# A change to a kernel

A Trainium2 kernel in Tile. Each change is traced through the code before it is run; then its result is given, and at the end why.

## The inputs

From the reference program:

~~~python
kernel_name = 'mk_flamingo_gated_d1_seqx_r4_4e5f4d'
~~~

The reference program's inputs, by name, type and shape:

~~~text
x: float32 [8, 256, 512]
ctx_2048: float32 [8, 256, 512]
mask_BxS2_bk0: bool [8, 256]
g_xattn: float32 [1]
g_ffn: float32 [1]
L0_ffn_w_router: float32 [8, 512]
L0_ffn_w_gate: float32 [8, 192, 512]
L0_ffn_w_up: float32 [8, 192, 512]
L0_ffn_w_down: float32 [8, 512, 192]
~~~

## The kernel

This version passes the check below.

~~~python
import math
from contextlib import ExitStack
import concourse.bass as bass
import concourse.tile as tile
from concourse import mybir
from concourse.masks import make_identity
from concourse._compat import with_exitstack
FP = mybir.dt.float32
I32 = mybir.dt.int32
U32 = mybir.dt.uint32
AF = mybir.ActivationFunctionType
ALU = mybir.AluOpType
AX = mybir.AxisListType
PSUM = bass.MemoryType.PSUM
DRAM = bass.MemoryType.DRAM
PE, DVE, ACT, POOL, SP = (getattr(mybir.EngineType, n) for n in ("PE", "DVE", "Activation", "Pool", "SP"))
P = 128
B, S, D, M = 8, 256, 512, 256
E, I = 8, 192
T = B * S
TT = S // P
NT = T // P
HC = D // P
MC = M // P
IH = I // 2
LT = T // P
LS = 4
NS = LS * E
ND = 2 * (LT - LS)
NQ = NS + ND
EARLY = 4
CV = 64
NP = B // 2
N0 = 4
E1 = E + 1
LG, NM, DW, RS, R2 = D, D + E, D + E1, D + E1 + 1, D + E1 + 2
XU = D + E1 + 3
XW = D + 64
EPS = 1e-5
SC = 1.0 / math.sqrt(D)
BIG = 1e30
@with_exitstack
def gated_xattn_moe(ctx: ExitStack, tc: tile.TileContext, x, xT, ctxn, ctxT, mask, maskT, g_x, g_f, wr, wgu, wd, out):
    nc = tc.nc
    const = ctx.enter_context(tc.tile_pool(name="const", bufs=1))
    wp = ctx.enter_context(tc.tile_pool(name="w", bufs=1))
    xp = ctx.enter_context(tc.tile_pool(name="x", bufs=1))
    cp = ctx.enter_context(tc.tile_pool(name="ctx", bufs=3))
    wk = ctx.enter_context(tc.tile_pool(name="work", bufs=1))
    sm_ = ctx.enter_context(tc.tile_pool(name="small", bufs=4))
    rt = ctx.enter_context(tc.tile_pool(name="route", bufs=1))
    ps = ctx.enter_context(tc.tile_pool(name="ps", bufs=8, space=PSUM))
    dr = ctx.enter_context(tc.tile_pool(name="dr", bufs=1, space=DRAM))
    apart = []
    def make(pool, size, tag, bufs, shape, name):
        if not apart:
            return pool.tile(shape, FP, tag=tag, bufs=bufs, name=name)
        key = "bank" if tag == "ps" else name.split("_")[0]
        if key not in apart[0]:
            apart[0][key] = pool.tile([P, size], FP, tag=tag, bufs=bufs, name=name)
        n = math.prod(shape[1:])
        v = apart[0][key][0:shape[0], 0:n]
        return v if len(shape) == 2 else v.rearrange("p (a b) -> p a b", a=shape[1])
    def row(shape, name):
        return make(wk, 512, "row", 12, shape, name)
    def half(shape, name):
        return make(wk, 256, "half", 8, shape, name)
    def chunks(shape, name):
        return make(wk, 512, "xT", 4, shape, name)
    def bank(shape, name):
        return make(ps, 512, "ps", 8, shape, name)
    ident = const.tile([P, P], FP, name="ident")
    make_identity(nc, ident)
    ones = const.tile([P, P], FP, name="ones")
    nc.gpsimd.memset(ones, 1.0)
    expo = const.tile([P, 1], FP, name="expo")
    nc.gpsimd.memset(expo, -0.5)
    warm = const.tile([P, 1], FP, name="warm")
    nc.scalar.activation(warm, expo, AF.Exp)
    slot = const.tile([P, CV], FP, name="slot")
    nc.gpsimd.iota(slot, pattern=[[1, CV]], base=0, channel_multiplier=0, allow_small_or_imprecise_dtypes=True)
    mval = const.tile([P, MC, P], FP, name="mval")
    nc.gpsimd.memset(mval, 0.0)
    nc.gpsimd.iota(mval[:, :, 0], pattern=[[P, MC]], base=0, channel_multiplier=1, allow_small_or_imprecise_dtypes=True)
    mk0 = const.tile([P, B, MC], FP, name="mk0")
    nc.gpsimd.memset(mk0, 0.0)
    goff = const.tile([P, NP], FP, name="goff")
    for h in range(2):
        nc.gpsimd.iota(goff[h * CV:(h + 1) * CV, :], pattern=[[2 * M, NP]], base=h * M, channel_multiplier=0,
                       allow_small_or_imprecise_dtypes=True)
    below = const.tile([P, P], FP, name="below")
    nc.gpsimd.affine_select(out=below, in_=ones, pattern=[[1, P]], compare_op=ALU.is_gt, fill=0.0,
                            base=0, channel_multiplier=-1)
    busy = const.tile([P, D], FP, name="busy")
    nc.gpsimd.memset(busy, 0.0)
    mk8 = const.tile([P, B, MC], maskT.dtype, name="mk8")
    nc.sync.dma_start(out=mk8, in_=maskT)
    xall = xp.tile([P, NT, D], FP, name="xall")
    xs = [xall[:, i, :] for i in range(NT)]
    xTs = []
    def load_x(lo, hi):
        nc.sync.dma_start(out=xall[:, lo:hi, :], in_=x[lo * P:hi * P, :].rearrange("(i p) d -> p i d", p=P))
    def load_batch(b):
        t = cp.tile([P, HC, S], FP, tag="xT", bufs=3, name=f"xT_{b}")
        nc.sync.dma_start(out=t, in_=xT[b])
        xTs.append(t)
    wr_sb = wp.tile([P, HC, E], FP, name="wr_sb")
    nc.sync.dma_start(out=wr_sb, in_=wr)
    gates = const.tile([P, 2], FP, name="gates")
    nc.sync.dma_start(out=gates[:, 0:1], in_=g_x.unsqueeze(0).broadcast_to([P, 1]))
    nc.sync.dma_start(out=gates[:, 1:2], in_=g_f.unsqueeze(0).broadcast_to([P, 1]))
    load_x(0, TT)
    load_batch(0)
    load_batch(1)
    tg = const.tile([P, 2], FP, name="tg")
    wrc = wp.tile([P, HC, P], FP, name="wrc")
    GU, DN = HC * 2 * I, 2 * D
    wgu_sb = wp.tile([P, E * GU], FP, name="wgu_sb")
    wd_sb = wp.tile([IH, E * DN], FP, name="wd_sb")
    def load_half(n):
        e, part = divmod(n, 2)
        if part == 0:
            nc.sync.dma_start(out=wgu_sb[:, e * GU:(e + 1) * GU], in_=wgu[:, e * GU:(e + 1) * GU])
        else:
            nc.sync.dma_start(out=wd_sb[:, e * DN:(e + 1) * DN], in_=wd[:, e * DN:(e + 1) * DN])
    xc_d = dr.tile([T + 1, XW], FP, name="xc_d")
    mx = rt.tile([P, NT, 8], FP, name="mx")
    ix = rt.tile([P, NT, 8], U32, name="ix")
    table = bank([P, P], "table")
    ecol = const.tile([P, 4, E], FP, name="ecol")
    lbase = const.tile([1, E], FP, name="lbase")
    ltile = const.tile([P, E], FP, name="ltile")
    lfull = const.tile([1, E], FP, name="lfull")
    bump = const.tile([1, E], FP, name="bump")
    pick = const.tile([P, NS], FP, name="pick")
    cols = const.tile([P, P], FP, name="cols")
    idt = const.tile([P, NT, 2], FP, name="idt")
    prow = const.tile([P, 1], FP, name="prow")
    spare = const.tile([P, NQ], FP, name="spare")
    rowe = const.tile([P, E], FP, name="rowe")
    qplace = const.tile([P, ND], FP, name="qplace")
    zero = const.tile([1, XW], FP, name="zero")
    xadd = const.tile([P, NT, E1], FP, name="xadd")
    prs = [[const.tile([P, 2, CV], FP, name=f"pr_{h}_{t}") for t in range(TT)] for h in range(2)]
    xrs = [wk.tile([P, TT, XW], FP, name=f"xr_{k}") for k in range(4)]
    marks = [rt.tile([P, P], FP, name=f"mark_{k}") for k in range(2)]
    sofar = [rt.tile([P, P], FP, name=f"sofar_{k}") for k in range(2)]
    cTs = [cp.tile([P, HC, P + E1], FP, name=f"cT_{k}", bufs=1) for k in range(2)]
    KEEP = {}
    spacer = const.tile([1, 1], FP, name="spacer")
    def stats(src, nm):
        st = sm_.tile([P, 6], FP, tag="st", name=f"st_{nm}")
        nc.vector.bn_stats(st, src)
        mv = sm_.tile([P, 2], FP, tag="mv", name=f"mv_{nm}")
        nc.vector.bn_aggr(mv, st)
        return mv
    def turned(src, nm):
        pt = bank([P, HC, P], f"pt_{nm}")
        for c in range(HC):
            nc.tensor.transpose(pt[:, c, :], src[:, c * P:(c + 1) * P], ident)
        dst = chunks([P, HC, P], f"xT_{nm}")
        nc.scalar.copy(dst, pt)
        return dst
    cnt = rt.tile([P, B], FP, name="cnt")
    vgt = rt.tile([P, B], FP, name="vgt")
    hide = rt.tile([P, B, CV], FP, name="hide")
    vcol = rt.tile([P, NP], FP, name="vcol")
    nvcol = rt.tile([P, NP], FP, name="nvcol")
    many = rt.tile([1, 1], I32, name="many")
    few = rt.tile([P, 1], FP, name="few")
    gid = rt.tile([P, NP], U32, name="gid")
    mpos = rt.tile([P, B, MC], FP, name="mpos")
    cns = [cp.tile([P, D], FP, name=f"cn_{p}", tag="cn", bufs=NP) for p in range(NP)]
    cws = {}
    pidx = bank([P, P + NP], "pidx")
    def m_find():
        mkf = rt.tile([P, B, MC], FP, name="mkf")
        nc.vector.tensor_copy(mkf, mk8)
        nc.vector.tensor_copy(mk0[:, :, 1], mkf[:, :, 0])
        nc.vector.tensor_scalar(mpos, mkf, -1000.0, 1000.0, ALU.mult, ALU.add)
        pm, pn = bank([P, B, MC], "pm"), bank([P, B, MC], "pn")
        nc.tensor.matmul(pm, lhsT=below, rhs=mkf, start=True, stop=False)
        nc.tensor.matmul(pm, lhsT=ones, rhs=mk0, start=False, stop=True)
        nc.tensor.matmul(pn, lhsT=ones, rhs=mkf, start=True, stop=True)
        nc.vector.tensor_tensor(mpos, mpos, pm, ALU.add)
        KEEP["pn"] = pn
    def m_hot(p):
        oh = sm_.tile([P, MC, 2, CV], FP, tag="oh", bufs=2, name=f"oh_{p}")
        nc.vector.tensor_tensor(oh, slot.unsqueeze(1).unsqueeze(1).broadcast_to([P, MC, 2, CV]),
                                mpos.rearrange("p (n h) c -> p n c h", h=2)[:, p].unsqueeze(3).broadcast_to([P, MC, 2, CV]),
                                ALU.is_equal)
        KEEP["oh", p] = oh
    def m_pick(p):
        n, oh = P if p else 1, KEEP.pop(("oh", p))
        for c in range(MC):
            nc.tensor.matmul(pidx[:, p:p + n], lhsT=oh[:, c].rearrange("p h v -> p (h v)"), rhs=mval[:, c, 0:n],
                             start=(c == 0), stop=(c == MC - 1))
    def m_fetch(p):
        nc.vector.tensor_tensor(gid[:, p:p + 1], pidx[:, p:p + 1], goff[:, p:p + 1], ALU.add)
        nc.gpsimd.indirect_dma_start(out=cns[p], out_offset=None, in_=ctxn.rearrange("b m d -> (b m) d"),
                                     in_offset=bass.IndirectOffsetOnAxis(ap=gid[:, p:p + 1], axis=0))
    def m_count():
        nc.vector.tensor_reduce(cnt, KEEP.pop("pn"), AX.X, ALU.add)
        most = rt.tile([P, 1], FP, name="most")
        nc.vector.tensor_reduce(most, cnt, AX.X, ALU.max)
        nc.vector.tensor_copy(many, most[0:1, :])
        KEEP["most"] = most
    def m_gates():
        nc.vector.tensor_scalar(few, KEEP["most"], float(CV), None, ALU.is_le)
        nc.vector.tensor_scalar(vgt, cnt, 1.0, few, ALU.min, ALU.mult)
        nc.vector.tensor_scalar(vgt, vgt, tg[:, 0:1], None, ALU.mult)
        pairs = vgt.rearrange("p (n h) -> p h n", h=2)
        for h in range(2):
            nc.vector.tensor_copy(vcol[h * CV:(h + 1) * CV, :], pairs[h * CV:(h + 1) * CV, h, :])
        nc.vector.tensor_scalar(nvcol, vcol, -1.0, None, ALU.mult)
    def r_centre():
        pw = bank([P, HC, E], "pw")
        nc.tensor.matmul(pw, lhsT=ones, rhs=wr_sb, start=True, stop=True)
        wm = rt.tile([P, E], FP, name="wm")
        nc.vector.tensor_reduce(wm, pw.rearrange("p c e -> p e c"), AX.X, ALU.add)
        nc.vector.scalar_tensor_tensor(wrc[:, :, 0:E], wm.unsqueeze(1).broadcast_to([P, HC, E]), -1.0 / D, wr_sb,
                                       ALU.mult, ALU.add)
        for t in cTs:
            nc.gpsimd.tensor_copy(t[:, :, P:P + E1], wrc[:, :, 0:E1])
    def m_mean(p):
        if p:
            KEEP["cmv", p] = stats(cns[p], f"c{p}")
        else:
            whole, total = row([P, D], "whole"), sm_.tile([P, 1], FP, name="total")
            nc.scalar.activation(whole, cns[p], AF.Copy, scale=1.0 / D, accum_out=total)
            KEEP["cmv", p] = total
    def m_centre(p):
        g = row([P, D], f"cc_{p}")
        nc.scalar.activation(g, cns[p], AF.Identity, bias=KEEP["cmv", p][:, 0:1], scale=-1.0)
        KEEP["cc", p] = g
    def m_turn(p):
        g = KEEP.pop(("cc", p))
        pt = bank([P, HC, P], f"pt_c{p}")
        for c in range(HC):
            nc.tensor.transpose(pt[:, c, :], g[:, c * P:(c + 1) * P], ident)
        nc.scalar.copy(cTs[p % 2][:, :, 0:P], pt)
    def m_route(p):
        pc = bank([P, P], f"pc_{p}")
        for c in range(HC):
            nc.tensor.matmul(pc, lhsT=cTs[p % 2][:, c, 0:P], rhs=wrc[:, c, :], start=(c == 0), stop=(c == HC - 1))
        cws[p] = sm_.tile([P, P], FP, tag="cw", bufs=2, name=f"cw_{p}")
        nc.scalar.activation(cws[p], pc, AF.Copy, scale=nvcol[:, p:p + 1])
        nc.scalar.activation(cws[p][:, E:E1], KEEP.pop(("cmv", p))[:, 0:1], AF.Copy, scale=nvcol[:, p:p + 1])
        nc.scalar.activation(cns[p], cns[p], AF.Copy, scale=vcol[:, p:p + 1])
    def m_hide(b):
        nc.gpsimd.tensor_scalar(hide[:, b, :], slot, cnt[:, b:b + 1], BIG, ALU.is_ge, ALU.mult)
    def long_way():
        cT = wgu_sb[:, 0:HC * M].rearrange("p (c m) -> p c m", c=HC)
        cn = wgu_sb[:, HC * M:HC * M + MC * D].rearrange("p (c d) -> p c d", c=MC)
        mk = rt.tile([P, M], mask.dtype, name="mk")
        one = {k: rt.tile([P, n], FP, name=k) for k, n in
               (("l_st", 6), ("l_mv", 2), ("l_rs", 1), ("l_vg", 1), ("l_nmx", 1), ("l_den", 1), ("l_ng", 1))}
        mv, rs, vg, nmx, den, ng = (one[k] for k in ("l_mv", "l_rs", "l_vg", "l_nmx", "l_den", "l_ng"))
        load_x(TT, NT)
        for b in range(B):
            nc.gpsimd.dma_start(out=mk, in_=mask[b:b + 1, :].broadcast_to([P, M]))
            nc.gpsimd.dma_start(out=cT, in_=ctxT[b])
            nc.gpsimd.dma_start(out=cn, in_=ctxn[b].rearrange("(c p) d -> p c d", p=P))
            neg = half([P, M], "ln")
            nc.vector.tensor_scalar(neg, mk, -1.0, BIG, ALU.add, ALU.mult)
            nc.vector.tensor_reduce(vg, mk, AX.X, ALU.max)
            nc.vector.tensor_mul(vg, vg, tg[:, 0:1])
            for i in range(b * TT, (b + 1) * TT):
                nc.vector.bn_stats(one["l_st"], xs[i])
                nc.vector.bn_aggr(mv, one["l_st"])
                nc.gpsimd.tensor_scalar(mv[:, 1:2], mv[:, 1:2], EPS, None, ALU.add)
                nc.gpsimd.tensor_tensor(rs, mv[:, 1:2], expo, ALU.pow)
                nc.gpsimd.tensor_tensor(ng, mv[:, 0:1], rs, ALU.mult)
                nc.gpsimd.tensor_scalar(ng, ng, -1.0, None, ALU.mult)
                xa = row([P, D], "lx")
                nc.scalar.activation(xa, xs[i], AF.Identity, bias=ng, scale=rs)
                xaT = turned(xa, "l")
                psc = bank([P, M], "psc_l")
                for c in range(HC):
                    nc.tensor.matmul(psc, lhsT=xaT[:, c, :], rhs=cT[:, c, :], start=(c == 0), stop=(c == HC - 1))
                sc = half([P, M], "ls")
                nc.vector.tensor_tensor_reduce(sc, psc, neg, -SC, BIG, ALU.add, ALU.min, nmx)
                pr = half([P, M], "lp")
                nc.scalar.activation(pr, sc, AF.Exp, bias=nmx, scale=-1.0, accum_out=den)
                nc.vector.reciprocal(den, den)
                nc.gpsimd.tensor_tensor(den, den, vg, ALU.mult)
                ppt = bank([P, MC, P], "ppt_l")
                for c in range(MC):
                    nc.tensor.transpose(ppt[:, c, :], pr[:, c * P:(c + 1) * P], ident)
                prT = half([P, MC, P], "lt")
                nc.scalar.copy(prT, ppt)
                pav = bank([P, D], "pav_l")
                for c in range(MC):
                    nc.tensor.matmul(pav, lhsT=prT[:, c, :], rhs=cn[:, c, :], start=(c == 0), stop=(c == MC - 1))
                more = row([P, D], "lm")
                nc.scalar.activation(more, pav, AF.Copy, scale=den)
                nc.vector.tensor_add(xs[i], xs[i], more)
                moreT = turned(more, "l")
                plg = bank([P, E1], "plg_l")
                for c in range(HC):
                    nc.tensor.matmul(plg, lhsT=moreT[:, c, :], rhs=wrc[:, c, 0:E1], start=(c == 0), stop=(c == HC - 1))
                nc.scalar.copy(xadd[:, i, :], plg)
    def a_stats(i):
        if i % 2 == 0:
            KEEP["mv", i // 2] = sm_.tile([P, 2, 2], FP, tag="mvp", bufs=3, name=f"mvp_{i}")
        st = sm_.tile([P, 6], FP, tag="st", name=f"st_{i}")
        nc.vector.bn_stats(st, xs[i])
        nc.vector.bn_aggr(KEEP["mv", i // 2][:, i % 2, :], st)
    def a_scale(k):
        var = KEEP.pop(("mv", k))[:, :, 1]
        nc.gpsimd.tensor_scalar(var, var, float(D), D * EPS, ALU.mult, ALU.add)
        rs = sm_.tile([P, 2], FP, tag="rs", bufs=3, name=f"rs_{k}")
        nc.gpsimd.tensor_tensor(rs, var, expo.broadcast_to([P, 2]), ALU.pow)
        KEEP["rs", k] = rs
    def a_scores(i):
        b, t = divmod(i, TT)
        p, h = divmod(b, 2)
        both = bank([P, P + E1], f"psc_{i}")
        for c in range(HC):
            nc.tensor.matmul(both, lhsT=xTs[b][:, c, t * P:(t + 1) * P], rhs=cTs[p % 2][:, c, :],
                             start=(c == 0), stop=(c == HC - 1))
        sc = sm_.tile([P, CV], FP, tag="sc", bufs=2, name=f"sc_{i}")
        top = sm_.tile([P, 1], FP, tag="top", name=f"top_{i}")
        nc.vector.tensor_tensor_reduce(sc, both[:, h * CV:(h + 1) * CV], hide[:, b, :],
                                       KEEP["rs", i // 2][:, i % 2:i % 2 + 1], 10 * BIG, ALU.add, ALU.min, top)
        den = sm_.tile([P, 1], FP, tag="den", name=f"den_{i}")
        nc.scalar.activation(prs[h][t][:, h, :], sc, AF.Exp, bias=top, scale=-1.0, accum_out=den)
        xw = sm_.tile([P, E1], FP, tag="xw", name=f"xw_{i}")
        nc.vector.tensor_add(xw, both[:, P:P + E1], xadd[:, i, :])
        KEEP["den", i], KEEP["xw", i] = den, xw
    def a_probs(i):
        b, t = divmod(i, TT)
        r = sm_.tile([P, 1], FP, tag="r", name=f"r_{i}")
        nc.vector.reciprocal(r, KEEP.pop(("den", i)))
        ppt = bank([P, 2 * P], f"ppt_{i}")
        nc.tensor.transpose(ppt[:, 0:P], prs[b % 2][t].rearrange("p h v -> p (h v)"), ident)
        prT = half([P, P], f"prT_{i}")
        nc.scalar.copy(prT, ppt[:, 0:P])
        KEEP["prT", i], KEEP["r", i], KEEP["ppt", i] = prT, r, ppt
    def a_values(i):
        p, k, t = i // TT // 2, i // 2, i % 2
        if t == 0:
            KEEP["xr", k] = xrs[k % 4]
        lg = KEEP["xr", k][:, t, LG:LG + E1]
        prT, r, pcw = KEEP.pop(("prT", i)), KEEP.pop(("r", i)), KEEP.pop(("ppt", i))[:, P:2 * P]
        nc.tensor.matmul(pcw, lhsT=prT, rhs=cws[p], start=True, stop=True, skip_group_check=True)
        pav = bank([P, D], f"pav_{i}")
        nc.tensor.matmul(pav, lhsT=prT, rhs=cns[p], start=True, stop=True)
        nc.vector.scalar_tensor_tensor(lg, pcw[:, 0:E1], r, KEEP.pop(("xw", i)), ALU.mult, ALU.add)
        nc.vector.max(mx[:, i, :], lg[:, 0:E])
        nc.vector.max_index(ix[:, i, :], mx[:, i, :], lg[:, 0:E])
        if i == NT - 1:
            f_mark(k)
        nc.vector.scalar_tensor_tensor(xs[i], pav, r, xs[i], ALU.mult, ALU.add)
    def f_centre(i):
        xr = KEEP["xr", i // 2][:, i % 2, :]
        nc.scalar.activation(xr[:, 0:D], xs[i], AF.Identity, bias=xr[:, NM:NM + 1])
    def f_square(i):
        xr = KEEP["xr", i // 2][:, i % 2, :]
        if i % 2 == 0:
            KEEP["ve", i // 2] = sm_.tile([P, 2], FP, tag="ve", bufs=3, name=f"ve_{i}")
        square = row([P, D], f"sq_{i}")
        nc.scalar.activation(square, xr[:, 0:D], AF.Square, scale=2.0 / math.sqrt(D),
                             accum_out=KEEP["ve", i // 2][:, i % 2:i % 2 + 1])
    def f_scale(k):
        ve = KEEP.pop(("ve", k))
        d = sm_.tile([P, 2], FP, tag="d", bufs=3, name=f"d_{k}")
        by = nc.vector if k == NT // 2 - 1 else nc.gpsimd
        by.tensor_scalar(ve, ve, 4.0 * EPS, None, ALU.add)
        nc.gpsimd.tensor_tensor(KEEP["xr", k][:, :, RS], ve, expo.broadcast_to([P, 2]), ALU.pow)
        by.tensor_sub(d, mx[:, 2 * k:2 * k + 2, 1], mx[:, 2 * k:2 * k + 2, 0])
        KEEP["d", k] = d
    def f_weigh(k):
        xr, d = KEEP.pop(("xr", k)), KEEP.pop(("d", k))
        for t in range(2):
            nc.scalar.activation(d[:, t:t + 1], d[:, t:t + 1], AF.Tanh, scale=xr[:, t, RS:RS + 1])
        nc.scalar.activation(xr[:, :, R2], xr[:, :, RS], AF.Square)
        nc.scalar.activation(xr[:, :, DW], d, AF.Copy, scale=tg[:, 1:2])
        nc.scalar.dma_start(out=xc_d[2 * k * P:2 * (k + 1) * P, :].rearrange("(t p) c -> p t c", p=P), in_=xr)
    def f_mark(k):
        hot = sm_.tile([P, 4, E], FP, tag="hot", bufs=2, name=f"hot_{k}")
        nc.vector.tensor_tensor(hot.rearrange("p (t k) e -> p t k e", t=2), ecol.rearrange("p (t k) e -> p t k e", t=2),
                                ix[:, 2 * k:2 * k + 2, 0:2].unsqueeze(3).broadcast_to([P, 2, 2, E]), ALU.is_equal)
        each = hot.rearrange("p (t k) e -> p t k e", t=2)
        m, a, b = marks[k % 2], sofar[k % 2], sofar[(k + 1) % 2]
        by = nc.vector if k == NT // 2 - 1 else nc.gpsimd
        by.tensor_add(m[:, 0:2 * E].rearrange("p (t e) -> p t e", t=2), each[:, :, 0, :], each[:, :, 1, :])
        by.tensor_add(a[:, E:2 * E], a[:, 0:E], m[:, 0:E])
        by.tensor_add(b[:, 0:E], a[:, E:2 * E], m[:, E:2 * E])
        KEEP["hot", k] = hot
    def f_total(k):
        total = bank([P, P], f"total_{k}")
        nc.tensor.matmul(total, lhsT=ones, rhs=sofar[(k + 1) % 2], start=True, stop=True)
        KEEP["total"] = total
    def f_rank(k):
        rank = bank([P, P], f"rank_{k}")
        nc.tensor.matmul(rank, lhsT=below, rhs=marks[k % 2], start=True, stop=False)
        nc.tensor.matmul(rank, lhsT=ones, rhs=sofar[k % 2], start=False, stop=True)
        at = sm_.tile([P, 4, E], FP, tag="at", bufs=2, name=f"at_{k}")
        nc.vector.tensor_tensor(at.rearrange("p (t k) e -> p t k e", t=2),
                                KEEP.pop(("hot", k)).rearrange("p (t k) e -> p t k e", t=2),
                                rank[:, 0:2 * E].rearrange("p (t e) -> p t e", t=2).unsqueeze(2).broadcast_to([P, 2, 2, E]),
                                ALU.mult)
        pos = sm_.tile([P, 4], I32, tag="pos", bufs=2, name=f"pos_{k}")
        with nc.allow_low_precision(reason="whole numbers under 2 ** 16"):
            nc.vector.tensor_reduce(pos, at, AX.X, ALU.add)
        high = sm_.tile([P, 4], I32, tag="high", bufs=2, name=f"high_{k}")
        nc.vector.tensor_scalar(high, pos, 7, None, ALU.arith_shift_right)
        low = sm_.tile([P, 4], FP, tag="low", bufs=2, name=f"low_{k}")
        nc.vector.scalar_tensor_tensor(low, high, -float(P), pos, ALU.mult, ALU.add)
        last = k == NT // 2 - 1
        if last:
            f_scale(k)
        at_row, at_col = row([P, 4, P], f"ar_{k}"), row([P, 4, P], f"ac_{k}")
        nc.vector.tensor_tensor(at_row, cols.unsqueeze(1).broadcast_to([P, 4, P]), high.unsqueeze(2).broadcast_to([P, 4, P]),
                                ALU.is_equal)
        for n in range(4):
            i = 2 * k + n // 2
            by = nc.vector if k >= NT // 2 - 2 and n < 2 else nc.gpsimd
            by.tensor_scalar(at_col[:, n, :], cols, low[:, n:n + 1], idt[:, i, n % 2:n % 2 + 1], ALU.is_equal, ALU.mult)
        KEEP["at", k] = at_row, at_col
    def f_table(k):
        at_row, at_col = KEEP.pop(("at", k))
        for n in range(4):
            nc.tensor.matmul(table, lhsT=at_row[:, n, :], rhs=at_col[:, n, :], start=False, stop=True, skip_group_check=True)
    def f_close():
        nc.vector.tensor_tensor(bump, lfull, KEEP["total"][0:1, 0:E], ALU.subtract)
        nc.vector.tensor_scalar(bump, bump, 0.0, None, ALU.max)
        s = sofar[EARLY // 2 % 2][0:1, 0:E]
        nc.vector.tensor_add(s, s, bump)
    def free(inst, group):
        nc.gpsimd.memset(spacer, 0.0)
        inst = inst.ins
        tc.declare_no_dep(inst, group=group, reason="other rows")
        tc.add_to_no_dep_group(group, inst)
    def constants():
        nc.gpsimd.memset(wrc, 0.0)
        nc.gpsimd.memset(wrc[:, :, E:E1], -1.0 / D)
        nc.gpsimd.iota(lbase, pattern=[[T, E]], base=0, channel_multiplier=0, allow_small_or_imprecise_dtypes=True)
        nc.gpsimd.memset(xadd, 0.0)
        nc.gpsimd.memset(zero, 0.0)
        for h in range(2):
            for t in range(TT):
                nc.gpsimd.memset(prs[h][t], 0.0)
    def more_constants():
        any_ = dict(allow_small_or_imprecise_dtypes=True)
        nc.gpsimd.iota(ecol, pattern=[[0, 4], [1, E]], base=0, channel_multiplier=0, **any_)
        for t in marks + sofar:
            nc.gpsimd.memset(t, 0.0)
        nc.gpsimd.tensor_copy(sofar[0][0:1, 0:E], lbase)
        nc.gpsimd.iota(cols, pattern=[[1, P]], base=0, channel_multiplier=0, **any_)
        nc.gpsimd.iota(idt, pattern=[[P, NT], [-2 * T, 2]], base=-T, channel_multiplier=1, **any_)
        nc.gpsimd.iota(prow, pattern=[[0, 1]], base=0, channel_multiplier=1, **any_)
        nc.gpsimd.iota(spare, pattern=[[0, NQ]], base=0, channel_multiplier=1, **any_)
        nc.gpsimd.iota(spare[:, E:NS].rearrange("p (e n) -> p e n", e=E), pattern=[[0, E], [P, LS - 1]], base=P,
                       channel_multiplier=1, **any_)
        nc.gpsimd.tensor_scalar(lfull, lbase, float(P), None, ALU.add)
        nc.gpsimd.affine_select(out=pick[:, 0:E], in_=ones[:, 0:E], pattern=[[-LT, E]], compare_op=ALU.is_equal, fill=0.0,
                                base=0, channel_multiplier=1)
        nc.gpsimd.affine_select(out=pick[:, E:NS].rearrange("p (e n) -> p e n", e=E),
                                in_=ones[:, E:NS].rearrange("p (e n) -> p e n", e=E), pattern=[[-LT, E], [-1, LS - 1]],
                                compare_op=ALU.is_equal, fill=0.0, base=-1, channel_multiplier=1)
        for t in xrs:
            nc.gpsimd.memset(t[:, :, XU:XW], 0.0)
    def no_tokens():
        nc.gpsimd.dma_start(out=xc_d[T:T + 1, :], in_=zero)
    def last_constants():
        any_ = dict(allow_small_or_imprecise_dtypes=True)
        nc.gpsimd.iota(ltile, pattern=[[-LT, E]], base=-LS, channel_multiplier=0, **any_)
        nc.gpsimd.affine_select(out=rowe, in_=ones[:, 0:E], pattern=[[-LT, E]], compare_op=ALU.is_ge, fill=0.0,
                                base=0, channel_multiplier=1)
        nc.gpsimd.affine_select(out=rowe, in_=rowe, pattern=[[LT, E]], compare_op=ALU.is_gt, fill=0.0,
                                base=LT, channel_multiplier=-1)
        nc.gpsimd.iota(qplace, pattern=[[1, ND]], base=LS, channel_multiplier=-1, **any_)
        place = rt.tile([P, E], FP, name="place")
        nc.gpsimd.iota(place, pattern=[[LT, E]], base=0, channel_multiplier=0, **any_)
        nc.gpsimd.tensor_tensor(place, place, rowe, ALU.mult)
        KEEP["place"] = place
    def place_rows():
        first = rt.tile([P, 1], FP, name="first")
        nc.vector.tensor_reduce(first, KEEP.pop("place"), AX.X, ALU.add)
        inside = rt.tile([P, 1], FP, name="inside")
        nc.vector.tensor_sub(inside, prow, first)
        nc.vector.tensor_scalar(inside, inside, float(LS), 1000.0, ALU.is_lt, ALU.mult)
        nc.vector.tensor_scalar(qplace, qplace, first, inside, ALU.add, ALU.add)
    ids = rt.tile([P, NQ], U32, name="ids")
    gids = rt.tile([P, NQ], U32, name="gids")
    eqi = rt.tile([1, ND], I32, name="eqi")
    nt_i = rt.tile([1, 1], I32, name="nt_i")
    sel = rt.tile([P, ND], FP, name="sel")
    sign = rt.tile([P, NQ], FP, name="sign")
    mixed = rt.tile([P, 2, NQ], FP, name="mixed")
    end = rt.tile([P, E], FP, name="end")
    def numbers():
        u = rt.tile([P, E], I32, name="u")
        nc.vector.tensor_scalar(u, KEEP.pop("total")[:, 0:E], float(P - 1), None, ALU.add)
        nc.vector.tensor_scalar(u, u, 7, None, ALU.arith_shift_right)
        nti = rt.tile([P, E], FP, name="nti")
        nc.vector.tensor_tensor(nti, u, ltile, ALU.add)
        nc.vector.tensor_scalar(nti, nti, 0.0, None, ALU.max)
        nc.vector.tensor_tensor_scan(end, ones[:, 0:E], nti, 0.0, ALU.mult, ALU.add)
        nc.vector.tensor_sub(nti, end, nti)
        begin = rt.tile([P, 1], FP, name="begin")
        nc.vector.tensor_mul(nti, nti, rowe)
        nc.vector.tensor_reduce(begin, nti, AX.X, ALU.add)
        nc.vector.tensor_scalar(sel, qplace, begin, None, ALU.is_equal)
        past = row([P, ND * E], "past")[0:1].rearrange("o (q e) -> o q e", q=ND)
        nc.vector.tensor_tensor(past, end[0:1].unsqueeze(1).broadcast_to([1, ND, E]),
                                cols[0:1, 0:ND].unsqueeze(2).broadcast_to([1, ND, E]), ALU.is_le)
        pn = rt.tile([1, ND], FP, name="pn")
        nc.vector.tensor_reduce(pn, past, AX.X, ALU.add)
        nc.vector.tensor_scalar(eqi, pn, float(E - 1), None, ALU.min)
        nc.vector.tensor_copy(nt_i, end[0:1, E - 1:E])
    def take_table(nm):
        KEEP["tb"] = row([P, P], f"tb_{nm}")
        nc.scalar.copy(KEEP["tb"], table)
    def read_table(by, lo, hi):
        pid = bank([P, hi - lo], f"pid_{lo}")
        nc.tensor.matmul(pid, lhsT=KEEP["tb"], rhs=by, start=True, stop=True)
        a, b = mixed[:, 0, lo:hi], mixed[:, 1, lo:hi]
        nc.vector.scalar_tensor_tensor(a, pid, 0.0, spare[:, lo:hi], ALU.is_equal, ALU.mult)
        nc.vector.tensor_scalar(b, pid, -float(T) - 0.5, 2.0 * T, ALU.is_lt, ALU.mult)
        nc.vector.scalar_tensor_tensor(a, pid, float(T), a, ALU.add, ALU.add)
        nc.vector.tensor_tensor(ids[:, lo:hi], a, b, ALU.add)
        nc.vector.tensor_scalar(gids[:, lo:hi], ids[:, lo:hi], T if lo else EARLY * P - 1, None, ALU.min)
        nc.vector.tensor_scalar(sign[:, lo:hi], b, 1.0 / T, -1.0, ALU.mult, ALU.add)
    def x_store(k):
        nc.sync.dma_start(out=out[2 * k * P:2 * (k + 1) * P, :].rearrange("(i p) d -> p i d", p=P), in_=xall[:, 2 * k:2 * k + 2, :])
    def on(f, i, n=NT):
        if 0 <= i < n:
            f(i)
    KEEP["ring"], RING = 0, 8
    def gather(q):
        k = RING if apart else KEEP["ring"]
        g = xall.rearrange("p i d -> p (i d)")[:, k * XW:(k + 1) * XW]
        if not apart:
            KEEP["ring"] = (k + 1) % RING
        src = xc_d[0:EARLY * P, :] if q < E else xc_d[:, :]
        nc.gpsimd.indirect_dma_start(out=g, out_offset=None, in_=src,
                                     in_offset=bass.IndirectOffsetOnAxis(ap=gids[:, q:q + 1], axis=0))
        KEEP["xg", q] = g
    def turn(q):
        KEEP["xgT", q] = turned(KEEP["xg", q], f"g{q}")
    def span(w, at, n):
        return w[:, at:at + n] if isinstance(at, int) else w[:, bass.ds(at, n)]
    def gate_up(q):
        if q < NS:
            v = KEEP["own", q] = q if q < E else (q - E) // (LS - 1)
        else:
            v = nc.values_load(eqi[0:1, q - NS:q - NS + 1], engines=[PE], min_val=0, max_val=E - 1,
                               skip_runtime_bounds_check_because="a count of comparisons, at most E - 1")
        KEEP["v", q] = v
        xgT = KEEP.pop(("xgT", q))
        pgu = bank([P, 2 * I], f"pgu_{q}")
        for c in range(HC):
            nc.tensor.matmul(pgu, lhsT=xgT[:, c, :], rhs=span(wgu_sb, v * GU + c * 2 * I, 2 * I),
                             start=(c == 0), stop=(c == HC - 1))
        xg = KEEP["xg", q]
        th = half([P, I], f"th_{q}")
        nc.scalar.activation(th, pgu[:, 0:I], AF.Tanh, scale=xg[:, RS:RS + 1])
        nc.vector.scalar_tensor_tensor(th, th, 1.0, pgu[:, 0:I], ALU.add, ALU.mult)
        h = half([P, I], f"h_{q}")
        nc.vector.scalar_tensor_tensor(h, th, xg[:, R2:R2 + 1], pgu[:, I:2 * I], ALU.mult, ALU.mult)
        KEEP["h", q] = h
    def flip(q):
        h = KEEP.pop(("h", q))
        pht = bank([IH, 2, P], f"pht_{q}")
        for k in range(2):
            nc.tensor.transpose(pht[:, k, :], h[:, k * IH:(k + 1) * IH], ident)
        hT = half([IH, 2, P], f"hT_{q}")
        nc.vector.tensor_copy(hT, pht)
        KEEP["hT", q] = hT
    def down(q):
        hT, v = KEEP.pop(("hT", q)), KEEP.pop(("v", q))
        py = bank([P, D], f"py_{q}")
        for k in range(2):
            nc.tensor.matmul(py, lhsT=hT[:, k, :], rhs=span(wd_sb, v * DN + k * D, D),
                             start=(k == 0), stop=(k == 1))
        y, xg = row([P, D], f"y_{q}"), KEEP.pop(("xg", q))
        w = sm_.tile([P, 1], FP, tag="w", name=f"w_{q}")
        nc.vector.tensor_scalar(w, xg[:, DW:DW + 1], sign[:, q:q + 1], tg[:, 1:2], ALU.mult, ALU.add)
        nc.scalar.activation(y, py, AF.Copy, scale=w)
        inst = nc.gpsimd.indirect_dma_start(out=out[:, :], out_offset=bass.IndirectOffsetOnAxis(ap=ids[:, q:q + 1], axis=0),
                                            in_=y, in_offset=None, compute_op=ALU.add)
        if E - 1 <= q < NS:
            free(inst, f"e{KEEP['own', q]}")
    AHEAD = 4
    order = [*range(E - 1)]
    for e in range(E):
        if e == E - 1:
            order.append(e)
        order += [E + e * (LS - 1) + n for n in range(LS - 1)]
        if e in (1, 2, 3, 5)[:N0]:
            order.append(NS + sum(q >= NS for q in order))
    def at(f, s):
        if 0 <= s < len(order):
            f(order[s])
    def step(s):
        at(gather, s + AHEAD)
        at(gate_up, s)
        at(flip, s - 1)
        at(turn, s + 2)
        at(down, s - 2)
    def more_tiles():
        v = nc.values_load(nt_i[0:1, 0:1], engines=[PE, DVE, ACT, POOL, SP], min_val=0, max_val=ND,
                           skip_runtime_bounds_check_because="tiles that the lists fill")
        with tc.If(v > N0):
            apart.append({})
            for q in range(NS + N0, NQ):
                for f in (gather, turn, gate_up, flip, down):
                    f(q)
            apart.clear()
    with tc.manual_schedule(engines={PE, DVE, ACT, POOL, SP}):
        tc.mark_branch_hint_location("long", engines=[PE])
        m_find()
        m_hot(0)
        m_pick(0)
        m_fetch(0)
        m_count()
        nc.scalar.activation(tg, gates, AF.Tanh)
        constants()
        a_stats(0)
        a_stats(1)
        a_scale(0)
        r_centre()
        m_hide(0)
        idle = bank([P, D], "idle")
        for n in range(3):
            nc.tensor.matmul(idle, lhsT=ones, rhs=busy, start=True, stop=True)
        v = nc.values_load(many[0:1, 0:1], engines=[PE, DVE, ACT, POOL, SP], min_val=0, max_val=M,
                           skip_runtime_bounds_check_because="rows of a memory")
        with tc.If(v > CV, label="long") as cmp:
            apart.append({})
            long_way()
        apart.clear()
        with cmp.Else():
            nc.scalar.copy(xs[TT][:, 0:1], cns[0][:, 0:1])
            load_x(TT, 2 * TT)
            load_x(2 * TT, NT // 2)
            load_x(NT // 2, NT)
        load_batch(2)
        m_mean(0)
        m_centre(0)
        m_turn(0)
        m_gates()
        for s in range(NT + 2):
            odd = s % 2
            p, part = divmod(s, 4)
            on(a_probs, s - 1)
            if s == EARLY + 2:
                f_close()
            if s in (NT - 2, NT - 1):
                for n in range(2):
                    gather(order[2 * (s - NT + 2) + n])
            on(f_centre, s - 2)
            if s:
                on(a_stats, s + 3)
                if not odd:
                    on(a_scale, (s + 2) // 2, NT // 2)
            if s != 1:
                on(a_scores, s)
            if s == 0:
                m_hot(1)
                m_hot(2)
                for b in range(1, B):
                    m_hide(b)
                more_constants()
                a_scores(1)
                m_route(0)
                m_pick(1)
                a_stats(2)
                m_fetch(1)
                a_stats(3)
                a_scale(1)
            if 1 <= s < NP - 1:
                m_pick(s + 1)
                m_fetch(s + 1)
                if s + 2 < NP:
                    m_hot(s + 2)
            on(f_square, s - 2)
            if odd:
                on(f_rank, (s - 3) // 2, NT // 2)
            if s == EARLY + 3:
                read_table(pick[:, 0:E], 0, E)
            on(a_values, s - 1)
            if s == NT:
                turn(order[0])
            if s == 1:
                nc.tensor.matmul(table, lhsT=ones[0:1, :], rhs=zero[:, 0:P], start=True, stop=True)
            if odd:
                on(f_weigh, (s - 5) // 2, NT // 2 - 1)
            else:
                on(f_scale, (s - 4) // 2, NT // 2 - 1)
                on(f_mark, (s - 2) // 2, NT // 2 - 1)
                on(f_table, (s - 4) // 2, NT // 2 - 1)
            if s == NT - 4:
                last_constants()
            if s == NT - 2:
                place_rows()
            if s == EARLY + 1:
                f_total(EARLY // 2 - 1)
            if s == EARLY + 2:
                take_table("early")
            if s == 3:
                no_tokens()
            if s == NT + 1:
                turn(order[1])
                f_weigh(NT // 2 - 1)
                step(0)
                f_table(NT // 2 - 1)
                take_table("all")
                step(1)
                read_table(pick[:, E:NS], E, NS)
                step(2)
                f_total(NT // 2 - 1)
                step(3)
                numbers()
                step(4)
                read_table(sel, NS, NQ)
            if part == (1 if p else 2) and p + 1 < NP:
                m_mean(p + 1)
                m_centre(p + 1)
            if part == (2 if p else 3) and p + 1 < NP:
                m_turn(p + 1)
            if part == 0 and 0 < p < NP:
                m_route(p)
            if not odd:
                on(x_store, (s - 2) // 2, NT // 2)
            if not odd and 3 <= (s + 4) // 2 < B:
                load_batch((s + 4) // 2)
            if 2 <= s < 2 + E:
                load_half(s - 2)
            if s == NT:
                for n in range(E, 2 * E):
                    load_half(n)
        for n in range(5, len(order) + 2):
            step(n)
        more_tiles()
def kernel(x, ctx_2048, mask_BxS2_bk0, g_xattn, g_ffn, L0_ffn_w_router, L0_ffn_w_gate, L0_ffn_w_up, L0_ffn_w_down):
    import numpy as np
    import concourse.bacc as bacc
    from concourse.bass_utils import run_bass_kernel_spmd
    x, ctxn, mask, g_x, g_f, wr, wg, wu, wd = (np.asarray(a) for a in (
        x, ctx_2048, mask_BxS2_bk0, g_xattn, g_ffn, L0_ffn_w_router, L0_ffn_w_gate, L0_ffn_w_up, L0_ffn_w_down))
    c = np.ascontiguousarray
    wgu = np.concatenate([wg, wu], axis=1)
    arrays = {
        "x": c(x.reshape(T, D)),
        "xT": c(x.reshape(B, S, HC, P).transpose(0, 3, 2, 1)),
        "ctxn": c(ctxn),
        "ctxT": c(ctxn.reshape(B, M, HC, P).transpose(0, 3, 2, 1)),
        "mask": c(mask),
        "maskT": c(mask.reshape(B, MC, P).transpose(2, 0, 1)),
        "g_x": c(g_x),
        "g_f": c(g_f),
        "wr": c(wr.reshape(E, HC, P).transpose(2, 1, 0)),
        "wgu": c(wgu.reshape(E, 2 * I, HC, P).transpose(3, 0, 2, 1).reshape(P, E * HC * 2 * I)),
        "wd": c(wd.reshape(E, D, 2, IH).transpose(3, 0, 2, 1).reshape(IH, E * 2 * D)),
    }
    nc = bacc.Bacc("TRN2", target_bir_lowering=False, num_devices=1, dynamic_dma_scratch_size=2048)
    args = [nc.dram_tensor(k, a.shape, mybir.dt.from_np(a.dtype), kind="ExternalInput").ap() for k, a in arrays.items()]
    args.append(nc.dram_tensor("out", (T + LS * P, D), FP, kind="ExternalOutput").ap())
    with tile.TileContext(nc) as tc:
        gated_xattn_moe(tc, *args)
    r = run_bass_kernel_spmd(nc, [arrays], core_ids=[0])
    return r.results[0]["out"][:T].reshape(B, S, D)
~~~

## The check

Each version is built for the chip and then run in the instruction-level simulator with its race detector on. The run must end, and the outputs must be finite and agree with the reference within bounds. A version can fail by a data race, a semaphore race, a deadlock, NaN or inf, wrong values, a read of memory that it has not written, or a refusal by the build. The simulator fills memory that was never written with NaN and refuses most reads of bytes that still belong to an earlier tile. Tile gives a tile its slot at its first write; tiles of one tag take their slots in the order in which the code first writes them, while other ready work may be reordered; a deadlock over slots is found when the kernel is built.

## Change 1, to the kernel above

~~~diff
--- before.py
+++ after.py
@@ -383,7 +383,7 @@
                                 ix[:, 2 * k:2 * k + 2, 0:2].unsqueeze(3).broadcast_to([P, 2, 2, E]), ALU.is_equal)
         each = hot.rearrange("p (t k) e -> p t k e", t=2)
         m, a, b = marks[k % 2], sofar[k % 2], sofar[(k + 1) % 2]
-        by = nc.vector if k == NT // 2 - 1 else nc.gpsimd
+        by = nc.vector if k >= NT // 2 - 2 else nc.gpsimd
         by.tensor_add(m[:, 0:2 * E].rearrange("p (t e) -> p t e", t=2), each[:, :, 0, :], each[:, :, 1, :])
         by.tensor_add(a[:, E:2 * E], a[:, 0:E], m[:, 0:E])
         by.tensor_add(b[:, 0:E], a[:, E:2 * E], m[:, E:2 * E])
@@ -529,7 +529,7 @@
     def on(f, i, n=NT):
         if 0 <= i < n:
             f(i)
-    KEEP["ring"], RING = 0, 8
+    KEEP["ring"], RING = 0, 12
     def gather(q):
         k = RING if apart else KEEP["ring"]
         g = xall.rearrange("p i d -> p (i d)")[:, k * XW:(k + 1) * XW]
@@ -584,7 +584,7 @@
                                             in_=y, in_offset=None, compute_op=ALU.add)
         if E - 1 <= q < NS:
             free(inst, f"e{KEEP['own', q]}")
-    AHEAD = 4
+    AHEAD = 6
     order = [*range(E - 1)]
     for e in range(E):
         if e == E - 1:
@@ -649,9 +649,6 @@
             on(a_probs, s - 1)
             if s == EARLY + 2:
                 f_close()
-            if s in (NT - 2, NT - 1):
-                for n in range(2):
-                    gather(order[2 * (s - NT + 2) + n])
             on(f_centre, s - 2)
             if s:
                 on(a_stats, s + 3)
@@ -677,6 +674,8 @@
                 m_fetch(s + 1)
                 if s + 2 < NP:
                     m_hot(s + 2)
+            if part == (2 if p else 3) and p + 1 < NP:
+                m_centre(p + 1)
             on(f_square, s - 2)
             if odd:
                 on(f_rank, (s - 3) // 2, NT // 2)
@@ -719,8 +718,7 @@
                 read_table(sel, NS, NQ)
             if part == (1 if p else 2) and p + 1 < NP:
                 m_mean(p + 1)
-                m_centre(p + 1)
-            if part == (2 if p else 3) and p + 1 < NP:
+            if part == 3 and p + 1 < NP:
                 m_turn(p + 1)
             if part == 0 and 0 < p < NP:
                 m_route(p)
@@ -733,6 +731,9 @@
             if s == NT:
                 for n in range(E, 2 * E):
                     load_half(n)
+            if NT - 2 <= s <= NT:
+                for n in range(2):
+                    gather(order[2 * (s - NT + 2) + n])
         for n in range(5, len(order) + 2):
             step(n)
         more_tiles()
~~~

### Trace

1. The diff, hunk by hunk.
 - `f_mark`: for k = 6 the three adds on `marks`/`sofar` go to the Vector engine as well as k = 7.
 - `RING` 8 to 12: the slots of `XW` = 576 columns inside `xall`.
 - `AHEAD` 4 to 6: `step(s)` gathers `order[s + 6]`, which touches `gids` and `xall`.
 - The pre-gathers at the head of s = 14, 15 go.
 - `m_centre(p + 1)` moves before `f_square`, one trip after `m_mean`; it uses tag "row".
 - `m_turn(p + 1)` runs at part 3 for all p; it uses tag "ps" and `cTs`.
 - Pre-gathers return at the end of s = 14, 15, 16, two each.

2. `f_mark` on the Vector engine. The operands `m`, `a`, `b`, `each` are fp32 SBUF tiles, all starting at partition 0, so the two inputs share a quadrant. At k = 6 (s = 14) it reads `sofar[0]`, written by the k = 5 call on GpSimd. Tile places the semaphore for that cross-engine read. `f_rank(6)` at s = 15 reads `marks[0]` and `sofar[0]` afterwards. Closed by `on(f_mark, (s - 2) // 2, NT // 2 - 1)` preceding `on(f_rank, (s - 3) // 2, ...)` by a trip.

3. Does a ring of 12 fit? Slots 0..11 end at 12·576 = 6912; the branch slot `k = RING` spans 6912..7488; `xall` has 16·512 = 8192 columns per partition. It fits.

4. Do gathers overwrite live `xs`? Slots 0..5 end at 3456, inside tile 6; `x_store(3)` for tiles 6 and 7 is issued at s = 8. Slots 6..11, filled from s = 17 on, reach into tile 13, stored by `x_store(6)` at s = 14. The one late reader, `f_centre(15)` at s = 17, reads columns 7680..8192, which no slot reaches. Slot reuse: `order[j + 12]` is gathered in step j + 6, while `down` of entry j ran in step j + 2. Closed by `at(down, s - 2)`.

5. The centre/turn move. p = 0: mean(1) at s = 2, centre(1) and turn(1) at s = 3, centre first in the body. p = 1: mean(2) at s = 5, centre(2) at s = 6, turn(2) at s = 7. `a_scores(8)` at s = 8 reads `cTs[0]`, written at s = 7. p = 2 repeats this at s = 9, 10, 11. `KEEP["cmv", p]` survives until `m_route`. The earlier readers of `cTs[0]`, `a_scores(0..3)` and `m_route(0)`, ended long before. The centred row now waits one trip; a few `sq`, `ar` and `ac` rows come in between, against 12 bufs. The extra bank in an odd trip is copied out by `nc.scalar.copy(cTs[p % 2]...)` at once, so no slot cycle appears.

6. Pre-gathers: s = 14 takes `order[0..1]`, s = 15 `order[2..3]`, s = 16 `order[4..5]`. These are q = 0..5. `turn(order[0])` at s = 16 uses the gather of s = 14; `turn(order[1])` at s = 17 likewise; `step(0)` turns `order[2]`, gathered at s = 15. Their `gids[:, 0:8]` were written by `read_table(pick[:, 0:E], 0, E)` at s = 7. Closed for these six.

7. Is `gids` written for what the steps now gather? `order` starts with `range(E - 1)` = 0..6, then for e = 0 come E + 0..2 = 8, 9, 10. So `order[6]` = 6 and `order[7]` = 8. At s = 17 the code runs `step(0)`, `f_table(7)`, `take_table("all")`, `step(1)`, `read_table(pick[:, E:NS], E, NS)`, `step(2)`.
 - `step(0)` gathers `order[6]` = 6: column 6, written at s = 7.
 - `step(1)` gathers `order[7]` = 8: it reads `gids[:, 8:9]` as row offsets.
 - The only writer of columns 8..31 is `read_table(..., E, NS)`, issued after `step(1)`.

8. Could something else fill column 8 first? `gids` comes from `rt` with bufs=1 under its own name, and its only write is `nc.vector.tensor_scalar(gids[:, lo:hi], ...)` in `read_table`. The earlier call covers 0..7. Tile takes dependencies in the order traced, so the later write becomes a write after this read and cannot move ahead of it. With `AHEAD` 4, `step(1)` took `order[5]` and `order[7]` waited for `step(3)`, behind the read. Thus the gather reads offsets that were never written, on every schedule. The tile already has its slot from s = 7, so nothing printed makes the build object.

9. Remaining: `step(2)` gathers `order[8]` = 9, after the read. The first dynamic tile, q = 32, is `order[13]`, gathered by step 7, after `read_table(sel, NS, NQ)`. Both are sound.

10. Weighing: ring, banks, centre move and engine change all close. The single fault is certain: in `step(1)` the indirect gather for q = 8 consumes `gids[:, 8:9]` before its only write. The forecast is that the simulator stops there on never-written memory (or on the out-of-range row index that its NaN fill gives), before any wrong value can reach the output.

Verdict before the run: it reads memory that it has not written, or goes out of bounds (chance of passing: 3 in 100).

### Result

The version read memory that it had not written, or went out of bounds.

~~~text
RuntimeError: Attempt to read data for sbuf tensor gids_171 (id: 71) accessed memory that's uninitialized
~~~

## Trying a fix

Steps 7 and 8 found it: `gids_171` is the `gids` tile, and its unwritten bytes are column 8, which `step(1)` gathers as `order[7]`. The columns from `E` on must be written first, so `read_table` moves ahead of `step(1)`, keeping `AHEAD` at 6.

~~~diff
--- before.py
+++ after.py
@@ -709,6 +709,6 @@
                 f_table(NT // 2 - 1)
                 take_table("all")
+                read_table(pick[:, E:NS], E, NS)
                 step(1)
-                read_table(pick[:, E:NS], E, NS)
                 step(2)
                 f_total(NT // 2 - 1)
~~~

Columns 8 to 31 are now written before the gather of q = 8, and `f_weigh(7)` already precedes it, so `xc_d` is complete. Column 32 is first needed in `step(7)`, after its read. The bank `pid_8` comes earlier among the 8 banks, but its inputs come from work traced earlier, so no wait cycle is expected. A hidden overlap in the ring of 12 remains a small risk. Chance of passing: 88 in 100.

The patched version passed the check.

The run confirms that writing columns 8 to 31 before `step(1)` cures the fault; the patched version was not run on a chip. `AHEAD`, the ring and the moved calls stay. The patch puts `read_table` ahead of all of `step(1)`, though only its gather needed the order. "The columns from `E` on must be written first" is too wide: columns 32 and up are rightly still written after `step(4)`.

## Why change 1 failed

The rule comes from the check: a gather's read of never-written offsets is refused. Traced order makes the later write wait for the read, so no schedule saves it. In the passing kernel `AHEAD = 4` protected these lines: `step(1)` took `order[5]`, whose column the `read_table` call at s = 7 had already written.

By the code a chip would be harmed too (not run): leftover SBUF bytes would choose the row of `xc_d`, while `ids` later scatters to the proper row.

The trace in hindsight. Step 7 decided it, and step 8 rightly excluded another writer and any reordering.

Step 5 is false in "The centred row now waits one trip": for p = 0 centre and turn are both in s = 3, so it waits none, and for p = 1 and 2 the one-trip wait existed before (p = 1: centre s = 5, turn s = 6, now 6 and 7; p = 2: 9 and 10, now 10 and 11). The fault does not depend on it.

The result settles step 10's alternative of an out-of-range index: the read of the offsets themselves was refused. The patched version keeps the ring, bank and engine changes and passes in the simulator, though no run tested any of them alone.

To carry over. When a prefetch distance over an ordered work list grows, map the newly reached entry of each early step to the index column it reads, and check that the call writing that column comes earlier in the code.
